# Edge pass of the graph attention: the fourth visit's segment sum and its accumulation are deferred into the next group's step, on TensorE and VectorE

A Trainium2 kernel in raw Bass, reviewed for correctness before it was run.

## The reference

~~~python
import numpy as np
import jax
import jax.numpy as jnp
def _softmax(x, axis=-1):
    return jax.nn.softmax(x, axis=axis)
def _gelu(x):
    return jax.nn.gelu(x, approximate=True)
def _silu(x):
    return jax.nn.silu(x)
def _sigmoid(x):
    return jax.nn.sigmoid(x)
def _layernorm(x, axis=-1, eps=1e-05):
    m = jnp.mean(x, axis=axis, keepdims=True)
    v = jnp.var(x, axis=axis, keepdims=True)
    return (x - m) / jnp.sqrt(v + eps)
def _scatter_add(tgt, idx, src, axis=0):
    return tgt.at[idx].add(src)
def _segment_sum(src, seg, n):
    return jax.ops.segment_sum(src, seg, n)
kernel_name = 'mk_gnn_ffn_d1_gnn_r16_d79496'
def setup_inputs(seed: int=0):
    np.random.seed(seed)
    _w = jnp.asarray
    def _rec_inputs():
        import jax
        import jax.numpy as jnp
        _gk = jax.random.key(seed)
        x = 7.22e-05 + 1 * jax.random.normal(jax.random.fold_in(_gk, 1), (3125, 256), jnp.float32)
        src = jax.random.randint(jax.random.fold_in(_gk, 2), (100000,), 0, 3125, jnp.int32)
        dst = jnp.minimum((3125 * jax.random.uniform(jax.random.fold_in(_gk, 3), (100000,)) ** 2.0).astype(jnp.int32), 49999)
        _o = jnp.argsort(dst, stable=True)
        src = src[_o]
        dst = dst[_o]
        return (x, src, dst)
    x, src, dst = _rec_inputs()
    def _L0_gnn_setup():
        import jax, jax.numpy as jnp
        import numpy as np
        import math
        N = 2048
        E = N * 16
        D = 256
        H = 8
        DH = 32
        TD = H * DH
        FFN = 1024
        L = 2
        EPS = 1e-05
        def _layernorm(x, g, b):
            mu = jnp.mean(x, axis=-1, keepdims=True)
            var = jnp.mean(jnp.square(x - mu), axis=-1, keepdims=True)
            return (x - mu) * jax.lax.rsqrt(var + EPS) * g + b
        key = jax.random.key(seed)
        ks = jax.random.split(key, 16)
        w = lambda k, *s: jax.random.normal(k, s, dtype=jnp.float32) * 0.02
        return {'x': jax.random.normal(ks[0], (N, D), dtype=jnp.float32), 'edge_index': jax.random.randint(ks[1], (2, E), 0, N, dtype=jnp.int64).astype(jnp.int32), 'w_in': w(ks[2], D, D), 'b_in': jnp.zeros((D,), jnp.float32), 'ln1_g': jnp.ones((L, D), jnp.float32), 'ln1_b': jnp.zeros((L, D), jnp.float32), 'ln2_g': jnp.ones((L, D), jnp.float32), 'ln2_b': jnp.zeros((L, D), jnp.float32), 'wq': w(ks[3], L, D, TD), 'bq': jnp.zeros((L, TD), jnp.float32), 'wk': w(ks[4], L, D, TD), 'bk': jnp.zeros((L, TD), jnp.float32), 'wv': w(ks[5], L, D, TD), 'bv': jnp.zeros((L, TD), jnp.float32), 'wo': w(ks[6], L, TD, D), 'bo': jnp.zeros((L, D), jnp.float32), 'w1': w(ks[7], L, D, FFN), 'b1': jnp.zeros((L, FFN), jnp.float32), 'w2': w(ks[8], L, FFN, D), 'b2': jnp.zeros((L, D), jnp.float32)}
    _L0_gnn_all = _L0_gnn_setup()
    _L0_gnn_in = {k: v for k, v in _L0_gnn_all.items() if k in ('w_in', 'b_in', 'ln1_g', 'ln1_b', 'ln2_g', 'ln2_b', 'wq', 'bq', 'wk', 'bk', 'wv', 'bv', 'wo', 'bo', 'w1', 'b1', 'w2', 'b2')}
    del _L0_gnn_all
    def _L0_ffn_setup():
        import math
        import jax, jax.numpy as jnp
        import numpy as np
        CAPACITY_FACTOR = 1.25
        TOP_K = 2
        LN_EPS = 1e-05
        def _layer_norm(x, gamma, beta):
            mu = jnp.mean(x, axis=-1, keepdims=True)
            var = jnp.var(x, axis=-1, keepdims=True)
            return (x - mu) * jax.lax.rsqrt(var + LN_EPS) * gamma + beta
        key = jax.random.key(seed)
        ks = jax.random.split(key, 4)
        B, S, D, F, E = (8, 256, 256, 512, 8)
        x = jax.random.normal(ks[0], (B, S, D), dtype=jnp.float32)
        Wr = jax.random.normal(ks[1], (D, E), dtype=jnp.float32) / np.sqrt(D)
        br = jnp.zeros((E,), jnp.float32)
        W1 = jax.random.normal(ks[2], (E, D, F), dtype=jnp.float32) / np.sqrt(D)
        b1 = jnp.zeros((E, F), jnp.float32)
        W2 = jax.random.normal(ks[3], (E, F, D), dtype=jnp.float32) / np.sqrt(F)
        b2 = jnp.zeros((E, D), jnp.float32)
        gamma = jnp.ones((D,), jnp.float32)
        beta = jnp.zeros((D,), jnp.float32)
        return {'x': x, 'Wr': Wr, 'br': br, 'W1': W1, 'b1': b1, 'W2': W2, 'b2': b2, 'gamma': gamma, 'beta': beta}
    _L0_ffn_all = _L0_ffn_setup()
    _L0_ffn_in = {k: v for k, v in _L0_ffn_all.items() if k in ('Wr', 'br', 'W1', 'b1', 'W2', 'b2', 'gamma', 'beta')}
    del _L0_ffn_all
    return {'x': x, 'src': src, 'dst': dst, 'L0_gnn_w_in': _L0_gnn_in['w_in'], 'L0_gnn_b_in': _L0_gnn_in['b_in'], 'L0_gnn_ln1_g': _L0_gnn_in['ln1_g'], 'L0_gnn_ln1_b': _L0_gnn_in['ln1_b'], 'L0_gnn_ln2_g': _L0_gnn_in['ln2_g'], 'L0_gnn_ln2_b': _L0_gnn_in['ln2_b'], 'L0_gnn_wq': _L0_gnn_in['wq'], 'L0_gnn_bq': _L0_gnn_in['bq'], 'L0_gnn_wk': _L0_gnn_in['wk'], 'L0_gnn_bk': _L0_gnn_in['bk'], 'L0_gnn_wv': _L0_gnn_in['wv'], 'L0_gnn_bv': _L0_gnn_in['bv'], 'L0_gnn_wo': _L0_gnn_in['wo'], 'L0_gnn_bo': _L0_gnn_in['bo'], 'L0_gnn_w1': _L0_gnn_in['w1'], 'L0_gnn_b1': _L0_gnn_in['b1'], 'L0_gnn_w2': _L0_gnn_in['w2'], 'L0_gnn_b2': _L0_gnn_in['b2'], 'L0_ffn_Wr': _L0_ffn_in['Wr'], 'L0_ffn_br': _L0_ffn_in['br'], 'L0_ffn_W1': _L0_ffn_in['W1'], 'L0_ffn_b1': _L0_ffn_in['b1'], 'L0_ffn_W2': _L0_ffn_in['W2'], 'L0_ffn_b2': _L0_ffn_in['b2'], 'L0_ffn_gamma': _L0_ffn_in['gamma'], 'L0_ffn_beta': _L0_ffn_in['beta']}
def reference(x, src, dst, L0_gnn_w_in, L0_gnn_b_in, L0_gnn_ln1_g, L0_gnn_ln1_b, L0_gnn_ln2_g, L0_gnn_ln2_b, L0_gnn_wq, L0_gnn_bq, L0_gnn_wk, L0_gnn_bk, L0_gnn_wv, L0_gnn_bv, L0_gnn_wo, L0_gnn_bo, L0_gnn_w1, L0_gnn_b1, L0_gnn_w2, L0_gnn_b2, L0_ffn_Wr, L0_ffn_br, L0_ffn_W1, L0_ffn_b1, L0_ffn_W2, L0_ffn_b2, L0_ffn_gamma, L0_ffn_beta):
    import jax
    import jax.numpy as jnp
    def _L0_gnn_ref(x, edge_index, w_in, b_in, ln1_g, ln1_b, ln2_g, ln2_b, wq, bq, wk, bk, wv, bv, wo, bo, w1, b1, w2, b2):
        import jax, jax.numpy as jnp
        import numpy as np
        import math
        N = 2048
        E = N * 16
        D = 256
        H = 8
        DH = 32
        TD = H * DH
        FFN = 1024
        L = 2
        EPS = 1e-05
        def _layernorm(x, g, b):
            mu = jnp.mean(x, axis=-1, keepdims=True)
            var = jnp.mean(jnp.square(x - mu), axis=-1, keepdims=True)
            return (x - mu) * jax.lax.rsqrt(var + EPS) * g + b
        n = x.shape[0]
        src0, dst0 = (edge_index[0], edge_index[1])
        deg = jax.ops.segment_sum(jnp.ones_like(src0, jnp.float32), dst0, num_segments=n)
        ar = jnp.arange(n, dtype=src0.dtype)
        src = jnp.concatenate([src0, ar])
        dst = jnp.concatenate([dst0, ar])
        h = x @ w_in + b_in
        scale = 1.0 / math.sqrt(DH)
        for l in range(L):
            xn = _layernorm(h, ln1_g[l], ln1_b[l])
            q = (xn @ wq[l] + bq[l]).reshape(n, H, DH)
            k = (xn @ wk[l] + bk[l]).reshape(n, H, DH)
            v = (xn @ wv[l] + bv[l]).reshape(n, H, DH)
            scores = jnp.einsum('ehd,ehd->eh', q[dst], k[src]) * scale
            m = jax.ops.segment_max(scores, dst, num_segments=n)
            ex = jnp.exp(scores - m[dst])
            z = jax.ops.segment_sum(ex, dst, num_segments=n)
            attn = ex / z[dst]
            agg = jax.ops.segment_sum(attn[:, :, None] * v[src], dst, num_segments=n)
            agg = jnp.where((deg > 0)[:, None, None], agg, 0.0)
            h = h + agg.reshape(n, TD) @ wo[l] + bo[l] * jnp.where(deg > 0, 1.0, 1.0)[:, None] * 0 + agg.reshape(n, TD) @ wo[l] * 0
            h = h - agg.reshape(n, TD) @ wo[l]
            h = h + (agg.reshape(n, TD) @ wo[l] + bo[l]) - bo[l] * 0
            xn2 = _layernorm(h, ln2_g[l], ln2_b[l])
            ffn = jax.nn.gelu(xn2 @ w1[l] + b1[l], approximate=False) @ w2[l] + b2[l]
            h = h + ffn
        return h
    def _L0_ffn_ref(x, Wr, br, W1, b1, W2, b2, gamma, beta):
        import math
        import jax, jax.numpy as jnp
        import numpy as np
        CAPACITY_FACTOR = 1.25
        TOP_K = 2
        LN_EPS = 1e-05
        def _layer_norm(x, gamma, beta):
            mu = jnp.mean(x, axis=-1, keepdims=True)
            var = jnp.var(x, axis=-1, keepdims=True)
            return (x - mu) * jax.lax.rsqrt(var + LN_EPS) * gamma + beta
        B, S, D = x.shape
        E = Wr.shape[1]
        N = B * S
        K = TOP_K
        logits = jnp.mean(x, axis=1) @ Wr + br
        routing_weights = jax.nn.softmax(logits, axis=-1)
        capacity = float(math.ceil(N * CAPACITY_FACTOR / E))
        expected_loads = routing_weights.sum(axis=0) * (N / B)
        scale = jnp.where(expected_loads > capacity, capacity / expected_loads, 1.0)
        routing_weights = jax.nn.softmax(routing_weights * scale, axis=-1)
        rw_tok = jnp.broadcast_to(routing_weights[:, None, :], (B, S, E)).reshape(N, E)
        top_w, top_i = jax.lax.top_k(rw_tok, K)
        top_w = jax.nn.softmax(top_w, axis=-1)
        xf = x.reshape(N, D)
        h = jax.nn.gelu(jnp.einsum('nd,edf->enf', xf, W1) + b1[:, None, :], approximate=False)
        y = jnp.einsum('enf,efd->end', h, W2) + b2[:, None, :]
        w_dense = jnp.zeros((N, E), x.dtype).at[jnp.arange(N)[:, None], top_i].add(top_w)
        out = jnp.einsum('ne,end->nd', w_dense, y).reshape(B, S, D)
        out = _layer_norm(out + x, gamma, beta)
        return out
    edge_index = jnp.stack([src, dst])
    x = x + _L0_gnn_ref(_layernorm(x, axis=-1), edge_index, L0_gnn_w_in, L0_gnn_b_in, L0_gnn_ln1_g, L0_gnn_ln1_b, L0_gnn_ln2_g, L0_gnn_ln2_b, L0_gnn_wq, L0_gnn_bq, L0_gnn_wk, L0_gnn_bk, L0_gnn_wv, L0_gnn_bv, L0_gnn_wo, L0_gnn_bo, L0_gnn_w1, L0_gnn_b1, L0_gnn_w2, L0_gnn_b2)
    x = x + _L0_ffn_ref(_layernorm(x, axis=-1)[None], L0_ffn_Wr, L0_ffn_br, L0_ffn_W1, L0_ffn_b1, L0_ffn_W2, L0_ffn_b2, L0_ffn_gamma, L0_ffn_beta)[0]
    return x
_drawn_inputs = setup_inputs
def setup_inputs(seed=0):
    import zlib
    import numpy as np
    out = dict(_drawn_inputs(seed))
    spreads = {'L0_gnn_b_in': (0.0, 0.1),
     'L0_gnn_ln1_g': (1.0, 0.6),
     'L0_gnn_ln1_b': (0.0, 0.534),
     'L0_gnn_ln2_g': (1.0, 0.2),
     'L0_gnn_ln2_b': (0.0, 0.49),
     'L0_gnn_bq': (0.0, 0.8),
     'L0_gnn_bk': (0.0, 0.8),
     'L0_gnn_bv': (0.0, 0.1),
     'L0_gnn_bo': (0.0, 0.1),
     'L0_gnn_b1': (0.0, 0.1),
     'L0_gnn_b2': (0.0, 0.1),
     'L0_ffn_br': (0.0, 0.1),
     'L0_ffn_b1': (0.0, 0.372),
     'L0_ffn_b2': (0.0, 0.1),
     'L0_ffn_gamma': (1.0, 0.2),
     'L0_ffn_beta': (0.0, 0.1)}
    factors = {'L0_gnn_wq': 8.0, 'L0_gnn_wk': 8.0}
    for name, (base, spread) in spreads.items():
        noise = np.random.default_rng([zlib.crc32(name.encode()), seed]).standard_normal(out[name].shape)
        drawn = base * np.exp(spread * noise) if base else spread * noise
        out[name] = jnp.asarray(drawn.astype(out[name].dtype))
    for name, factor in factors.items():
        out[name] = (out[name] * factor).astype(out[name].dtype)
    return out
~~~

## The kernel before

This version passed the check below.

Parts that the change does not touch are left out, as marked.

~~~python
from contextlib import ExitStack
import concourse.bass as bass
from concourse import mybir
ALU = mybir.AluOpType
ACT = mybir.ActivationFunctionType
AX = mybir.AxisListType
F32 = mybir.dt.float32
BF16 = mybir.dt.bfloat16
I32 = mybir.dt.int32
U32 = mybir.dt.uint32
N, D, E = 3125, 256, 100000
H, DH = 8, 32
LAYERS, FFN = 2, 1024
NEXP, FE, TOPK = 8, 512, 2
EPS = 1e-5
CAPACITY = float(-(-(N * 125) // (NEXP * 100)))
P = 128
TN = 125
NT = N // TN
BT = 5
NBATCH = NT // BT
BLK = 512
NBLK = -(-E // BLK)
CH = BLK // P
VG = 4
NG = -(-(NBLK + NT - 1) // VG)
NG += -(NG - 2) % 3
NV = NG * VG
GC = VG * CH
NC = NV * CH
HV = NV // 2
LB = NBLK // 2
BIG = 1e30
ROW = 2 * D
WOFF = D - 2 * H
WCOL = D + 2 * H
QC = D + H
SLOTS = 3
RING = SLOTS * GC * ROW
STEADY = (NG - 2) // SLOTS
USES = [len(range(s, NG, SLOTS)) for s in range(SLOTS)]
# ... lines 42 to 45 left out
class Steps:
# ... lines 47 to 52 left out
    def sync(self, eng, n=None):
        eng.wait_ge(self.sem, self.base + (self.n if n is None else n))
PASSES = {
    "in": ["norm", "turn", "proj", "norm", "turn", "qkv"],
# ... lines 57 to 62 left out
PREP_IND = 17
C_SP, C_ENDS, C_XY, C_DM, C_MU, C_ARG, C_SELF = 1, 5, 8, 10, 18, 21, 23
R_MEAN, R_E1, R_E2, R_E3, R_TOPW, R_WEIGHTS = 1, 4, 17, 38, 41, 46
W_STEPS = {"in": 7, "mid": 10, "last": 3}
H_STEPS = {"in": 5, "mid": 5, "last": 5, "moe": 0}
D_STEPS = {"in": 19, "mid": 24, "last": 16, "moe": 21}
def program(nc, A, out):
    ctx = ExitStack()
    with ctx, nc.allow_non_contiguous_dma(reason="index tables and columns of vectors, once"):
        def sb(name, shape, dt=F32):
            return ctx.enter_context(nc.sbuf_tensor(name, shape, dt))
        def sem(name):
            return ctx.enter_context(nc.semaphore(name))
        def scratch(name, shape, dt=F32):
            return nc.dram_tensor(name, shape, dt, kind="Internal").ap()
# ... lines 78 to 176 left out
        bank = [ctx.enter_context(nc.psum_tensor(f"bank{i}", [P, 512], F32)) for i in range(8)]
# ... lines 178 to 184 left out
        S = {n: sem(n) for n in (
# ... lines 186 to 192 left out
        PS = {k: {n: sem(f"{n}_{k}") for n in (
            "x_in", "x_late", "out_free", "head", "stat", "rs_ready", "rs_step", "dve", "tok", "turned", "evac", "mm", "bank_free", "up", "gelu", "kvc", "done")}
            for k in PASSES}
        CH_DVE, CH_PE, CH_ACT = 23, 5, 4
        W_TOTAL = {"in": 10, "mid": 26, "last": 34}
        PASS_NO = {"in": 0, "mid": 1, "last": 2, "moe": 3}
        b2_rows = x_in[0:1, 0:TOPK, :]
        MLP_CUT = ((0, 3 * TN), (3 * TN, 2 * TN))
        def tiles_of(engine, visit, n):
            _, t = nc.values_load_multi_w_load_instructions(
                t_row[0:1, bass.ds(visit, n)], engines=[engine], min_val=0, max_val=NT - 1,
                skip_runtime_bounds_check_because="t_row is a count cut off at NT - 1")
            return t
        def in_slots(eng, group, begun=False):
            if not begun:
                for k in range(SLOTS):
# ... lines 209 to 226 left out
        def _(sp):
# ... lines 228 to 236 left out
            for rows, col, pad in ((src_rows, o_load, fill_0), (dst_rows, o_load2, fill_m1)):
# ... lines 238 to 240 left out
                for at, k in ((E, n - BLK), (E + n - BLK, BLK)):
                    sp.dma_start(line[at:at + k].rearrange("(a e) -> a e", a=1), pad[:, 0:k].bitcast(I32)).then_inc(S["edges_copied"], 16)
            sp.wait_ge(S["keys"], 1)
            by_visit = "a (m p e) -> p (a m) e"
# ... lines 245 to 252 left out
            for hh in range(H):
                sp.dma_start(k_first[hh:hh + 1, :], firsts[0:1, :]).then_inc(S["lines_in"], 16)
                sp.dma_start(k_last[hh:hh + 1, :], firsts[P - 1:P, :]).then_inc(S["lines_in"], 16)
                sp.dma_start(a_f[hh:hh + 1, 0:NG], dl_line.rearrange("a (g e) -> (a e) g", e=GC * P)[0:1, :]).then_inc(S["lines_in"], 16)
            sp.wait_ge(S["penalties"], 1)
            sp.dma_start(pen_f[:, 0:NC * P].rearrange(by_visit, m=2, p=HV), b_pf).then_inc(S["lines_out"], 16)
# ... lines 259 to 286 left out
            def dense(kind):
# ... lines 288 to 291 left out
                def load_x(it):
                    sp.dma_start(x_in[:, :, :], rows(A["x"], it)).then_inc(s["x_late" if kind == "last" else "x_in"], 16)
                def load_h(it):
                    sp.dma_start(h_n[kind][:, :, :], rows(h_dram, it)).then_inc(s["x_in"], 16)
                def load_v(it):
                    sp.dma_start(own_v[:, :, :], rows(kv_in, it, D, ROW)).then_inc(s["x_in"], 16)
                def batch(it, last):
                    if not last:
# ... lines 300 to 338 left out
            def tables(layer, begin):
                def group(k, slot, first):
                    if not first:
                        hold(sp, S["agg"], k * VG + (layer * NV - (SLOTS - 1) * VG), S["sp_passed"])
                    t = S[f"tab{slot}"]
                    for hh in range(H):
                        sp.dma_start(pens[hh * GC:(hh + 1) * GC, slot, :, :],
                                     pen_lines[:, bass.ds(k * (GC * P), GC * P)].rearrange("a (c e) -> c a e", e=P)).then_inc(t, 16)
                    sp.dma_start(dt[:, slot, :], dl_line[:, bass.ds(k * (GC * P), GC * P)].to_broadcast([TN, GC * P])).then_inc(t, 16)
                if begin:
                    for k in range(SLOTS):
# ... lines 350 to 376 left out
            for i in range(TOPK):
                ex = sp.value_load(exp_ix[0:1, i:i + 1], min_val=0, max_val=NEXP - 1)
                sp.dma_start(w_up[:, :, i * FE:(i + 1) * FE], A["L0_ffn_W1"].rearrange("x (a p) n -> p (x a) n", p=P)[:, bass.ds(ex * 2, 2), :]).then_inc(r, 16)
                sp.dma_start(up_bias[:, i * f:(i + 1) * f], A["L0_ffn_b1"].rearrange("x (f p) -> p (x f)", p=P)[:, bass.ds(ex * f, f)]).then_inc(r, 16)
                sp.dma_start(w_down[:, i * f:(i + 1) * f, :], A["L0_ffn_W2"].rearrange("x (f p) n -> p (x f) n", p=P)[:, bass.ds(ex * f, f), :]).then_inc(r, 16)
                sp.dma_start(b2_rows[:, i, :], A["L0_ffn_b2"][bass.ds(ex, 1), :]).then_inc(r, 16)
            dense("moe")
        @block.gpsimd
        def _(pool):
# ... lines 386 to 395 left out
            for a, rows in enumerate((src_rows, dst_rows)):
                for m in range(2):
                    gps.indirect_dma_start(out=e_i[:, a, m, :].bitcast(I32), out_offset=None, in_=rows,
                                           in_offset=bass.IndirectOffsetOnAxis(ap=small[0:HV, 12 + m:13 + m].bitcast(U32), axis=0)).then_inc(S["rows_in"], 16)
            def dense(kind):
                s, n_norm = PS[kind], count(kind, "norm")
# ... lines 402 to 407 left out
            def gathers(layer):
                def group(k, slot, first):
                    if not first:
                        hold(pool, S["agg"], k * VG + (layer * NV - (SLOTS - 1) * VG - VG + 1), S["pool_passed"])
                    gps.tensor_copy(stage_ix[:, slot, :], src_ix[:, bass.ds(k * GC, GC)]).then_inc(S["ix_staged"], 1)
                    hold(pool, S["ix_staged"], k + (layer * NG + 1), S["pool_passed"])
                    for cc in range(GC):
                        if cc and cc % CH == 0 and not first:
                            hold(pool, S["agg"], k * VG + (layer * NV - SLOTS * VG + cc // CH + 1), S["pool_passed"])
                        gps.indirect_dma_start(out=chunk[:, slot, cc, :], out_offset=None, in_=table,
                                               in_offset=bass.IndirectOffsetOnAxis(ap=stage_ix[:, slot, cc:cc + 1], axis=0)).then_inc(gath[slot][cc // CH], 16)
                in_slots(pool, group)
            dense("in")
# ... lines 421 to 434 left out
        def _(pe):
# ... lines 436 to 448 left out
            mm.then_inc(S["turned_rows"], 1)
            ten.transpose(bank[0][0:H, 256:256 + P], lane_h[:, :], ident[:, :]).then_inc(S["turned_rows"], 1)
            def fold(kind):
                pe.wait_ge(S["w_in_dma"], 16 * W_TOTAL[kind])
# ... lines 453 to 462 left out
            def dense(kind):
# ... lines 464 to 467 left out
                FREE = [2, 3, 3, 4, 5]
                with pe.Fori(0, NBATCH) as it:
                    turn = used = kvc = 0
                    for stage in PASSES[kind]:
                        if stage == "turn":
                            for j in range(BT):
# ... lines 474 to 476 left out
                                for a in range(2):
                                    mm = ten.transpose(bank[j % 2][:, a * TN:(a + 1) * TN], tok[:, j, a * P:(a + 1) * P], ident[0:TN, 0:TN])
                                mm.then_inc(s["turned"], 1)
                            turn += BT
                        elif stage == "proj":
                            for j in range(BT):
                                pe.wait_ge(s["evac"], it * n_turn + turn - BT + j + 1)
                                pe.wait_ge(s["bank_free"], it * n_used + used + FREE[j])
                                o_ = bank[4 + j % 3][0:TN, 0:D]
                                ten.matmul(o_, ones[0:1, 0:TN], row_sq[:, :], start=True, stop=False)
                                for a in range(2):
                                    mm = ten.matmul(o_, tok_T[:, a, j * TN:(j + 1) * TN], w_sq[:, a, :], start=False, stop=(a == 1))
                                mm.then_inc(s["mm"], 1)
                            used += BT
                        elif stage == "mlp":
                            pe.wait_ge(s["evac"], it * n_turn + turn)
                            for n in range(n_mlp):
# ... lines 494 to 496 left out
                                for a in range(2):
                                    mm = ten.matmul(bank[n % 4][:, 0:cn], w_up[:, a, f * P:(f + 1) * P], tok_T[:, a, c0:c0 + cn], start=(a == 0), stop=(a == 1))
                                mm.then_inc(s["up"], 1)
                            pe.wait_ge(s["gelu"], it * n_mlp + n_mlp)
                            for j in range(BT):
                                pe.wait_ge(s["bank_free"], it * n_used + used + FREE[j])
                                o_ = bank[4 + j % 3][0:TN, 0:D]
                                ten.matmul(o_, ones[0:1, 0:TN], row_down[:, :], start=True, stop=False)
                                for f in range(FFN // P):
                                    mm = ten.matmul(o_, up_T[:, f, j * TN:(j + 1) * TN], w_down[:, f, :], start=False, stop=(f == FFN // P - 1))
                                mm.then_inc(s["mm"], 1)
                            used += BT
                        elif stage == "qkv":
                            for j in range(BT):
                                pe.wait_ge(s["evac"], it * n_turn + turn - BT + j + 1)
                                if j >= 2:
                                    pe.wait_ge(s["kvc"], it * BT + j - 1)
                                for c0, c1, b in ((0, 512, bank[4 + 2 * (j % 2)]), (512, 768, bank[5 + 2 * (j % 2)])):
                                    ten.matmul(b[0:TN, 0:c1 - c0], ones[0:1, 0:TN], row_qkv[:, c0:c1], start=True, stop=False)
                                    for a in range(2):
                                        mm = ten.matmul(b[0:TN, 0:c1 - c0], tok_T[:, a, j * TN:(j + 1) * TN], w_qkv[:, a, c0:c1], start=False, stop=(a == 1))
                                mm.then_inc(s["mm"], 1)
            def edges(layer):
                def queries(k, slot, t, pairs, first=False):
                    gk = k + layer * NG
                    if 0 in pairs:
                        pe.wait_ge(S["onehot"], gk + 1)
                        if not first:
                            pe.wait_ge(S["ss_copied"], gk)
                    for b in pairs:
                        if not (first and b < 2):
                            pe.wait_ge(S["q_used"], gk * (GC // 2) + b - 1)
                        for cc in (2 * b, 2 * b + 1):
                            hot = dt[:, slot, cc * P:(cc + 1) * P]
                            for p3 in range(3):
                                mm = ten.matmul(b_q[b % 2][:, cc % 2 * D:(cc % 2 + 1) * D], hot, qs[:, bass.ds(t[b // 2] * (3 * QC) + p3 * QC, D)], start=(p3 == 0), stop=(p3 == 2))
                            for p3 in range(3):
                                mm = ten.matmul(b_ss[:, cc * H:(cc + 1) * H], hot, qs[:, bass.ds(t[b // 2] * (3 * QC) + (p3 * QC + D), H)], start=(p3 == 0), stop=(p3 == 2))
                        mm.then_inc(S["q_ready"], 1)
                def turn_hot(k, slot, v, first):
                    if not (first and v == 0):
                        pe.wait_ge(S["hot_copied"], k * VG + (layer * NV + v))
                    for c4 in range(CH):
                        cc = v * CH + c4
                        mm = ten.transpose(hot_T[:, c4, 0:TN], dt[:, slot, cc * P:(cc + 1) * P], ident_b[0:TN, 0:TN])
                    mm.then_inc(S["hot_turned"], 1)
                def maxima(k, n):
                    pe.wait_ge(S["ch_dve"], (k + layer * NG) * CH_DVE + {1: C_SP, 2: C_ENDS, 3: C_XY}[n])
                    if n == 1:
                        mm = ten.transpose(b_ch[:, 0:P], sp_e[:, :, :].rearrange("p h c -> p (h c)"), ident[:, :])
                    elif n == 2:
                        mm = ten.matmul(b_ch[0:H, 128:160], lane_h[:, :], ends[:, :, :].rearrange("p a c -> p (a c)"), start=True, stop=True)
                    else:
                        mm = ten.matmul(b_ch[:, 160:192], lane_hT[:, :], flows, start=True, stop=True)
                    mm.then_inc(S["ch_pe"], 1)
                def step(k, slot, turn, first, left):
                    gk = k + layer * NG
                    first = first and layer == 0
                    if left:
                        t = tiles_of(mybir.EngineType.PE, (k + 1) * VG + 1, VG if left == 2 else VG - 1)
                        t1, t2 = (None,) + t[:VG - 1], t[VG - 1:]
                    def ahead(b):
                        if left:
                            queries(k + 1, (slot + 1) % SLOTS, t1, (b,))
                    def sums(v):
                        pe.wait_ge(S["hot_copied"], gk * VG + v + 1)
                        pe.wait_ge(S["w_ready"], gk * VG + v + 1)
                        if not (first and v < 2):
                            pe.wait_ge(S["agg_used"], gk * VG + v - 1)
                        for c4 in range(CH):
                            cc = v * CH + c4
                            mm = ten.matmul(b_acc[v % 2][0:TN, 0:WCOL], dhot[:, cc, :], chunk[:, slot, cc, WOFF:ROW], start=(c4 == 0), stop=(c4 == CH - 1))
                        mm.then_inc(S["agg"], 1)
                    turn_hot(k, slot, 0, first)
                    ahead(2)
                    pe.wait_ge(S["ch_dve"], gk * CH_DVE + C_MU)
                    ten.matmul(b_ch[0:TN, 192:192 + H], delta[:, :], r_diag[:, :], start=True, stop=True).then_inc(S["ch_pe"], 1)
                    ten.transpose(b_ch[:, 256:256 + P], f_lane[:, :], ident[:, :]).then_inc(S["ch_pe"], 1)
                    turn_hot(k, slot, 1, False)
                    ahead(3)
                    turn_hot(k, slot, 2, False)
                    ahead(4)
                    turn_hot(k, slot, 3, False)
                    ahead(5)
                    pe.wait_ge(S["ch_dve"], gk * CH_DVE + C_SELF)
                    sums(0)
                    ahead(6)
                    sums(1)
                    ahead(7)
                    sums(2)
                    if left == 2:
                        queries(k + 2, (slot + 2) % SLOTS, t2, (0,))
                    sums(3)
                    if left:
                        maxima(k + 1, 1)
                    if left == 2:
                        queries(k + 2, (slot + 2) % SLOTS, t2, (1,))
                    if left:
                        maxima(k + 1, 2)
                        maxima(k + 1, 3)
                queries(0, 0, tiles_of(mybir.EngineType.PE, 0, VG), range(GC // 2), layer == 0)
                maxima(0, 1)
                queries(1, 1, tiles_of(mybir.EngineType.PE, VG, 1), (0, 1))
                maxima(0, 2)
                maxima(0, 3)
                in_steps(pe, step)
            pe.wait_ge(S["prep_done"], 1)
            fold("in")
            pe.wait_ge(S["w_dve"], 1)
            dense("in")
            pe.wait_ge(S["pass_over"], 1)
            edges(0)
            fold("mid")
            pe.wait_ge(S["w_dve"], 2)
            dense("mid")
            pe.wait_ge(S["pass_over"], 2)
            edges(1)
            fold("last")
            pe.wait_ge(S["w_dve"], 3)
            dense("last")
            pe.wait_ge(S["pass_over"], 3)
            for a in range(2):
                for t in range(NT):
                    mm = ten.matmul(bank[0][:, a:a + 1], acc_t[:, t, a * P:(a + 1) * P], ones[0:TN, 0:1], start=(t == 0), stop=(t == NT - 1))
            mm.then_inc(S["route_pe"], 1)
            pe.wait_ge(S["route_dma"], 64)
            pe.wait_ge(S["route"], R_MEAN)
            for a in range(2):
                mm = ten.matmul(bank[1][0:1, 0:NEXP], small[:, a:a + 1], w_qkv[:, 0, a * NEXP:(a + 1) * NEXP], start=(a == 0), stop=(a == 1))
            mm.then_inc(S["route_pe"], 1)
            ten.matmul(bank[7][0:TN, :], ones[0:1, 0:TN], row_qkv[:, D:3 * D], start=True, stop=True).then_inc(S["route_pe"], 1)
            pe.wait_ge(S["route"], R_TOPW)
            ten.matmul(bank[2][:, 0:TOPK], ones[0:1, :], small[0:1, 62:64], start=True, stop=True).then_inc(S["route_pe"], 1)
            pe.wait_ge(S["route"], R_WEIGHTS)
            dense("moe")
        @block.scalar
        def _(act):
            def dense(kind):
                s = PS[kind]
                n_turn, n_mm = count(kind, "turn") * BT, count(kind, "proj", "mlp", "qkv") * BT
                n_mlp = FFN // P * 2
                with act.Fori(0, NBATCH) as it:
                    turn = mm = 0
                    for stage in PASSES[kind]:
# ... lines 641 to 650 left out
                        elif stage == "qkv":
                            act.wait_ge(s["out_free"], it + 1)
                            for j in range(BT):
# ... lines 654 to 656 left out
                                sca.activation(kv_b[:, j, 0:D], b0[0:TN, D:2 * D], ACT.Copy)
                                sca.activation(kv_b[:, j, D:ROW].rearrange("p (d h) -> p h d", h=H),
                                               b1[0:TN, 0:D].rearrange("p (h d) -> p h d", h=H), ACT.Copy).then_inc(s["kvc"], 1)
                        if stage in ("proj", "mlp"):
                            mm += BT
            def edges(layer):
                def copy_self(k, slot):
                    act.wait_ge(S["q_ready"], (k + layer * NG) * (GC // 2) + GC // 2)
                    sca.activation(ss_e[:, slot, :, :].rearrange("p h c -> p c h"), b_ss[:, 0:P].rearrange("p (c h) -> p c h", h=H), ACT.Copy).then_inc(S["ss_copied"], 1)
                def step(k, slot, turn, first, left):
                    gk = k + layer * NG
                    def copy_hot(v):
                        act.wait_ge(S["hot_turned"], gk * VG + v + 1)
                        sca.activation(dhot[:, v * CH:(v + 1) * CH, :], hot_T[:, :, 0:TN], ACT.Copy).then_inc(S["hot_copied"], 1)
                    c = S["ch_act"]
                    act.wait_ge(S["ch_dve"], gk * CH_DVE + C_DM)
                    sca.activation(m_new[:, 2:3], m_new[:, 1:2], ACT.Exp).then_inc(c, 1)
                    copy_hot(0)
                    copy_hot(1)
                    act.wait_ge(S["ch_dve"], gk * CH_DVE + C_ARG)
                    a0 = arg[:, 0, :].rearrange("p (h c) -> p c h", h=H)
                    if not (first and layer == 0):
                        act.wait_ge(S["w_ready"], gk * VG)
                    sca.activation(b_p[:, 0:P].rearrange("p (c h) -> p c h", h=H), a0, ACT.Exp).then_inc(c, 1)
                    sca.activation(chunk[:, slot, :, WOFF:WOFF + H], a0, ACT.Exp).then_inc(c, 1)
                    sca.activation(own_e[:, :], arg[:, 1, :], ACT.Exp).then_inc(c, 1)
                    copy_hot(2)
                    copy_hot(3)
                    if left == 2:
                        nn = (slot + 2) % SLOTS
                        act.wait_ge(S[f"tab{nn}"], turn(2) * ((H + 1) * 16) + (layer * USES[nn] + 1) * (H + 1) * 16)
                        sca.activation(dt[:, nn, :], dt[:, nn, :], ACT.Abs, bias=minus_p[0:TN, :]).then_inc(S["dl_abs"], 1)
                        act.wait_ge(S["dl_abs"], k + (layer * (NG - 2) + 1))
                        sca.activation(dt[:, nn, :], dt[:, nn, :], ACT.Relu, bias=ones[0:TN, 0:1], scale=-1.0).then_inc(S["onehot"], 1)
                    if left:
# ... lines 692 to 699 left out
            for n, (at, i_, w, b_) in enumerate(((R_E1, 8, NEXP, 58), (R_E2, 16, NEXP, 58), (R_E3, 60, TOPK, 58))):
                act.wait_ge(S["route"], at)
                sca.activation(small[0:1, i_:i_ + w], small[0:1, i_:i_ + w], ACT.Exp, bias=small[0:1, b_:b_ + 1]).then_inc(S["route_act"], 1)
            dense("moe")
        @block.vector
        def _(v):
# ... lines 706 to 801 left out
            def dense(kind):
# ... lines 803 to 847 left out
                def batch(it, last):
# ... lines 849 to 860 left out
                    for k, stage in enumerate(stages):
# ... lines 862 to 892 left out
                        elif stage == "qkv":
# ... lines 894 to 897 left out
                            st.sync(v)
                            q3 = qs[:, bass.ds(it * (BT * 3 * QC), BT * 3 * QC)].rearrange("p (j r c) -> p j r c", j=BT, r=3)
                            st.did(vec.tensor_copy(q3[:, :, 0, :], qf)); st.sync(v)
                            st.did(tt(qr, qf, q3[:, :, 0, :], ALU.subtract)); st.sync(v)
# ... lines 902 to 915 left out
                with v.Fori(0, NBATCH - 1) as it:
                    batch(it, False)
                batch(NBATCH - 1, True)
                v.sem_inc(S["pass_over"], 1)
            def edges(layer):
# ... lines 921 to 924 left out
                def scores(k, slot, turn, b):
                    gk = k + layer * NG
                    if b % 2 == 0:
                        v.wait_ge(gath[slot][b // 2], turn * (CH * 16) + (layer * USES[slot] + 1) * CH * 16)
                    v.wait_ge(S["q_ready"], gk * (GC // 2) + b + 1)
                    pair = chunk[:, slot, 2 * b:2 * b + 2, 0:D]
                    tt(pair, pair, b_q[b % 2][:, :].rearrange("p (c w) -> p c w", c=2), ALU.mult).then_inc(S["q_used"], 1)
                    if b % 2:
                        v.wait_ge(S["q_used"], gk * (GC // 2) + b + 1)
                        c0 = 2 * b - 2
                        vec.tensor_reduce(s_e[:, slot, :, c0:c0 + CH].rearrange("p h c -> p c h"),
                                          chunk[:, slot, c0:c0 + CH, 0:D].rearrange("p c (h d) -> p c h d", h=H), AX.X, ALU.add).then_inc(S["score"], 1)
                def pe(k, n):
                    v.wait_ge(S["ch_pe"], (k + layer * NG) * CH_PE + n)
                def scores_max(k, slot, st):
                    v.wait_ge(S["score"], (k + layer * NG) * VG + VG)
                    v.wait_ge(S["ss_copied"], k + (layer * NG + 1))
                    st.did(tt(sp_e[:, :, :], s_e[:, slot, :, :], ss_e[:, slot, :, :], ALU.max))
                    assert st.n == C_SP
                def in_chunks(k, slot, st):
                    pf, pb, sT = pens[:, slot, 0, :], pens[:, slot, 1, :], b_ch[:, 0:P]
                    pe(k, 1)
                    st.did(vec.tensor_tensor_scan(f_lane[:, 1:P], pf[:, 1:P], sT[:, 1:P], sT[:, 0:1], ALU.add, ALU.max))
                    st.did(vec.tensor_tensor_scan(b_lane[:, ::-1][:, 1:P], pb[:, ::-1][:, 1:P], sT[:, ::-1][:, 1:P], sT[:, P - 1:P], ALU.add, ALU.max))
                    st.sync(v)
                    st.did(ts(ends[:, 0, :], lane_c[:, 0, :], f_lane[:, P - 1:P], None, ALU.mult))
                    st.did(ts(ends[:, 1, :], lane_c[:, 0, :], b_lane[:, 0:1], None, ALU.mult))
                    assert st.n == C_ENDS
                    st.did(vec.tensor_copy(g_run[:, 0:1], g_run[:, GC:GC + 1]))
                def over_chunks(k, st):
                    st.sync(v)
                    pe(k, 2)
                    c0 = k * GC
                    st.did(vec.tensor_tensor_scan(g_run[:, 1:GC + 1], a_f[:, bass.ds(c0, GC)], b_ch[0:H, 128:128 + GC], g_run[:, 0:1], ALU.add, ALU.max))
                    st.did(vec.tensor_tensor_scan(h_run[:, 0:GC][:, ::-1], a_b[:, bass.ds(c0, GC)], b_ch[0:H, 128 + GC:128 + 2 * GC][:, ::-1], -BIG, ALU.add, ALU.max))
                    assert st.n == C_XY
                    st.sync(v)
                    st.did(tt(m_new[:, 0:1], h_run[:, 0:1], g_run[:, 0:1], ALU.max))
                    st.sync(v)
                    st.did(tt(m_new[:, 1:2], g_run[:, 0:1], m_new[:, 0:1], ALU.subtract))
                    assert st.n == C_DM
                def step(k, slot, turn, first, left):
                    gk = k + layer * NG
                    nxt = (slot + 1) % SLOTS
                    st = Steps(S["ch_dve"], gk * CH_DVE)
                    st.n = C_DM
                    head = Steps(S["ch_dve"], (gk + 1) * CH_DVE)
                    def do(ins):
                        st.did(ins)
                        st.sync(v)
                    def ahead(b):
                        if left:
                            scores(k + 1, nxt, turn(1), b)
                    def weigh(q):
                        val = chunk[:, slot, q * CH:(q + 1) * CH, D:ROW].rearrange("p c (d h) -> p c d h", h=H)
                        w = b_p[:, q * CH * H:(q + 1) * CH * H].rearrange("p (c a h) -> p c a h", c=CH, a=1).to_broadcast([P, CH, DH, H])
                        tt(val, val, w, ALU.mult).then_inc(S["w_ready"], 1)
                    def add(q, t):
                        v.wait_ge(S["agg"], gk * VG + q + 1)
                        if q == 0:
                            st.sync(v)
                        else:
                            v.wait_ge(S["agg_used"], gk * VG + q)
                        at = acc[:, bass.ds(t[q] * WCOL, WCOL)]
                        tt(at, at, b_acc[q % 2][0:TN, 0:WCOL], ALU.add).then_inc(S["agg_used"], 1)
                    pf, pb, sT = pens[:, slot, 0, :], pens[:, slot, 1, :], b_ch[:, 0:P]
                    st.did(ts(delta[:, :], iota_f[0:H, 0:TN], dl0[:, bass.ds(k, 1)], None, ALU.is_equal))
                    ahead(0)
                    pe(k, 3)
                    do(tt(xy_m[:, :, :], lane_c[:, :, :], b_ch[:, 160:192].rearrange("p (a c) -> p a c", a=2), ALU.mult))
                    do(vec.tensor_reduce(xy_l[:, :], xy_m[:, :, :], AX.X, ALU.add))
                    st.did(vec.tensor_tensor_scan(f_lane[:, :], pf, sT, xy_l[:, 0:1], ALU.add, ALU.max))
                    st.did(vec.tensor_tensor_scan(b_lane[:, ::-1], pb[:, ::-1], sT[:, ::-1], xy_l[:, 1:2], ALU.add, ALU.max))
                    v.wait_ge(S["ch_act"], gk * CH_ACT + 1)
                    do(ts(m_new[:, 3:4], m_new[:, 2:3], -1.0, None, ALU.add))
                    st.did(ts(r_diag[:, :], ident[0:H, 0:H], m_new[:, 3:4], None, ALU.mult))
                    st.did(tt(f_lane[:, :], f_lane[:, :], b_lane[:, :], ALU.max))
                    assert st.n == C_MU
                    ahead(1)
                    t = tiles_of(mybir.EngineType.DVE, k * VG, VG)
                    pe(k, 5)
                    st.did(ts(a_fac[:, :], b_ch[0:TN, 192:192 + H], 1.0, None, ALU.add))
                    mu = b_ch[:, 256:256 + P]
                    st.did(tt(arg[:, 0, :], s_e[:, slot, :, :].rearrange("p h c -> p (h c)"), mu, ALU.subtract))
                    st.did(tt(arg[:, 1, :], ss_e[:, slot, :, :].rearrange("p h c -> p (h c)"), mu, ALU.subtract))
                    assert st.n == C_ARG
                    st.sync(v, C_ARG - 2)
                    if not first:
                        v.wait_ge(S["agg_used"], gk * VG)
                    at = acc[:, bass.ds(t[0] * WCOL, WCOL)].rearrange("p (x h) -> p x h", h=H)
                    st.did(tt(at, at, a_fac[:, :].rearrange("p (a h) -> p a h", a=1).to_broadcast([TN, WCOL // H, H]), ALU.mult))
                    ahead(2)
                    ahead(3)
                    v.wait_ge(S["ch_act"], gk * CH_ACT + CH_ACT)
                    st.did(tt(chunk[:, slot, :, WOFF + H:WOFF + 2 * H], own_e[:, :].rearrange("p (h c) -> p c h", h=H),
                              last_col[:, bass.ds(k * GC, GC)].rearrange("p (c a) -> p c a", a=1).to_broadcast([P, GC, H]), ALU.mult))
                    assert st.n == C_SELF == CH_DVE
                    weigh(0)
                    ahead(4)
                    weigh(1)
                    ahead(5)
                    add(0, t)
                    weigh(2)
                    ahead(6)
                    add(1, t)
                    weigh(3)
                    ahead(7)
                    if left:
                        scores_max(k + 1, nxt, head)
                    add(2, t)
                    if left:
                        in_chunks(k + 1, nxt, head)
                    add(3, t)
                    if left:
                        over_chunks(k + 1, head)
                    else:
                        v.wait_ge(S["agg_used"], gk * VG + VG)
                onehot(0, 0, 0)
                onehot(1, 1, 0)
                es.did(vec.memset(acc[:, :], 0.0))
                es.did(vec.memset(g_run[:, GC:GC + 1], -BIG))
                es.sync(v)
                for b in range(GC // 2):
                    scores(0, 0, 0, b)
                head = Steps(S["ch_dve"], layer * NG * CH_DVE)
                scores_max(0, 0, head)
                in_chunks(0, 0, head)
                over_chunks(0, head)
                in_steps(v, step)
                v.sem_inc(S["edges_over"], 1)
            fold("in")
            dense("in")
            edges(0)
            fold("mid")
            dense("mid")
            edges(1)
            fold("last")
            dense("last")
            st = Steps(S["route"])
            def col(c, n=NEXP):
                return small[0:1, c:c + n]
            def softmax_top(x, e_no, n=NEXP):
                do(vec.tensor_reduce(col(58, 1), col(x, n), AX.X, ALU.max))
                do(ts(col(58, 1), col(58, 1), -1.0, None, ALU.mult))
                assert st.n == (R_E1, R_E2, R_E3)[e_no], (e_no, st.n)
                v.wait_ge(S["route_act"], e_no + 1)
                do(vec.tensor_reduce(col(59, 1), col(x, n), AX.X, ALU.add))
                do(vec.reciprocal(col(59, 1), col(59, 1)))
            v.wait_ge(S["route_pe"], 1)
            do(ts(small[:, 0:2], bank[0][:, 0:2], 1.0 / N, None, ALU.mult))
            assert st.n == R_MEAN
            v.wait_ge(S["route_pe"], 2)
            do(tt(col(8), bank[1][0:1, 0:NEXP], row_qkv[:, 0:NEXP], ALU.add))
            softmax_top(8, 0)
            do(ts(col(8), col(8), col(59, 1), None, ALU.mult))
            do(ts(col(16), col(8), float(N), None, ALU.mult))
            do(ts(col(24), col(16), CAPACITY, None, ALU.is_gt))
            do(ts(col(16), col(16), CAPACITY, None, ALU.max))
            do(vec.reciprocal(col(16), col(16)))
            do(ts(col(16), col(16), CAPACITY, -1.0, ALU.mult, ALU.add))
# ... lines 1085 to 1089 left out
            for i in range(TOPK):
                do(vec.tensor_reduce(col(60 + i, 1), col(16), AX.X, ALU.max))
                do(ts(col(24), col(16), col(60 + i, 1), None, ALU.is_equal))
                do(ts(col(32), col(24), -99.0, 99.0, ALU.mult, ALU.add))
# ... lines 1094 to 1112 left out
_INS = ["x", "src", "dst"] + [f"L0_gnn_{n}" for n in (
    "w_in", "b_in", "ln1_g", "ln1_b", "ln2_g", "ln2_b", "wq", "bq", "wk", "bk", "wv", "bv", "wo", "bo", "w1", "b1", "w2", "b2")] + [
    f"L0_ffn_{n}" for n in ("Wr", "br", "W1", "b1", "W2", "b2", "gamma", "beta")]
def kernel(**inputs):
    import numpy as _np
    import concourse.bacc as _bacc
    from concourse import mybir as _mybir
    from concourse.bass_utils import run_bass_kernel_spmd as _run
    nc = _bacc.Bacc("TRN2", target_bir_lowering=False, num_devices=1)
    arrays, args = {}, {}
    for name in _INS:
        a = _np.ascontiguousarray(inputs[name])
        arrays[f"in_{name}_dram"] = a
        args[name] = nc.dram_tensor(f"in_{name}_dram", a.shape, _mybir.dt.from_np(a.dtype), kind="ExternalInput").ap()
    out = nc.dram_tensor("out_0_dram", (N, D), _mybir.dt.float32, kind="ExternalOutput").ap()
# ... lines 1128 to 1131 left out
~~~

## The change

Each group of the edge loop ends with a critical chain in which the next group's running maxima pass back and forth between TensorE and VectorE. The change takes the group's last segment sum, `sums(k, slot, VG - 1)`, and its accumulation, `add(3, t)`, out of that chain. TensorE runs the sum at the head of the next step, and VectorE adds it after `ahead(1)` while it would otherwise wait for TensorE's reply. VectorE loads five tile numbers starting one visit earlier, and the last group of a layer still finishes its own sum and add.

~~~diff
--- before.py
+++ after.py
@@ -548,26 +548,29 @@
                         mm = ten.matmul(b_ch[0:H, 128:160], lane_h[:, :], ends[:, :, :].rearrange("p a c -> p (a c)"), start=True, stop=True)
                     else:
                         mm = ten.matmul(b_ch[:, 160:192], lane_hT[:, :], flows, start=True, stop=True)
                     mm.then_inc(S["ch_pe"], 1)
+                def sums(k, slot, v, first=False):
+                    gk = k + layer * NG
+                    pe.wait_ge(S["hot_copied"], gk * VG + v + 1)
+                    pe.wait_ge(S["w_ready"], gk * VG + v + 1)
+                    if not (first and v < 2):
+                        pe.wait_ge(S["agg_used"], gk * VG + v - 1)
+                    for c4 in range(CH):
+                        cc = v * CH + c4
+                        mm = ten.matmul(b_acc[v % 2][0:TN, 0:WCOL], dhot[:, cc, :], chunk[:, slot, cc, WOFF:ROW], start=(c4 == 0), stop=(c4 == CH - 1))
+                    mm.then_inc(S["agg"], 1)
                 def step(k, slot, turn, first, left):
                     gk = k + layer * NG
+                    if not first:
+                        sums(k - 1, (slot - 1) % SLOTS, VG - 1)
                     first = first and layer == 0
                     if left:
                         t = tiles_of(mybir.EngineType.PE, (k + 1) * VG + 1, VG if left == 2 else VG - 1)
                         t1, t2 = (None,) + t[:VG - 1], t[VG - 1:]
                     def ahead(b):
                         if left:
                             queries(k + 1, (slot + 1) % SLOTS, t1, (b,))
-                    def sums(v):
-                        pe.wait_ge(S["hot_copied"], gk * VG + v + 1)
-                        pe.wait_ge(S["w_ready"], gk * VG + v + 1)
-                        if not (first and v < 2):
-                            pe.wait_ge(S["agg_used"], gk * VG + v - 1)
-                        for c4 in range(CH):
-                            cc = v * CH + c4
-                            mm = ten.matmul(b_acc[v % 2][0:TN, 0:WCOL], dhot[:, cc, :], chunk[:, slot, cc, WOFF:ROW], start=(c4 == 0), stop=(c4 == CH - 1))
-                        mm.then_inc(S["agg"], 1)
                     turn_hot(k, slot, 0, first)
                     ahead(2)
                     pe.wait_ge(S["ch_dve"], gk * CH_DVE + C_MU)
                     ten.matmul(b_ch[0:TN, 192:192 + H], delta[:, :], r_diag[:, :], start=True, stop=True).then_inc(S["ch_pe"], 1)
@@ -578,23 +581,24 @@
                     ahead(4)
                     turn_hot(k, slot, 3, False)
                     ahead(5)
                     pe.wait_ge(S["ch_dve"], gk * CH_DVE + C_SELF)
-                    sums(0)
+                    sums(k, slot, 0, first)
                     ahead(6)
-                    sums(1)
+                    sums(k, slot, 1, first)
                     ahead(7)
-                    sums(2)
+                    sums(k, slot, 2)
                     if left == 2:
                         queries(k + 2, (slot + 2) % SLOTS, t2, (0,))
-                    sums(3)
                     if left:
                         maxima(k + 1, 1)
                     if left == 2:
                         queries(k + 2, (slot + 2) % SLOTS, t2, (1,))
                     if left:
                         maxima(k + 1, 2)
                         maxima(k + 1, 3)
+                    else:
+                        sums(k, slot, VG - 1)
                 queries(0, 0, tiles_of(mybir.EngineType.PE, 0, VG), range(GC // 2), layer == 0)
                 maxima(0, 1)
                 queries(1, 1, tiles_of(mybir.EngineType.PE, VG, 1), (0, 1))
                 maxima(0, 2)
@@ -984,9 +988,9 @@
                         if q == 0:
                             st.sync(v)
                         else:
                             v.wait_ge(S["agg_used"], gk * VG + q)
-                        at = acc[:, bass.ds(t[q] * WCOL, WCOL)]
+                        at = acc[:, bass.ds(t[max(q, 0)] * WCOL, WCOL)]
                         tt(at, at, b_acc[q % 2][0:TN, 0:WCOL], ALU.add).then_inc(S["agg_used"], 1)
                     pf, pb, sT = pens[:, slot, 0, :], pens[:, slot, 1, :], b_ch[:, 0:P]
                     st.did(ts(delta[:, :], iota_f[0:H, 0:TN], dl0[:, bass.ds(k, 1)], None, ALU.is_equal))
                     ahead(0)
@@ -1000,9 +1004,12 @@
                     st.did(ts(r_diag[:, :], ident[0:H, 0:H], m_new[:, 3:4], None, ALU.mult))
                     st.did(tt(f_lane[:, :], f_lane[:, :], b_lane[:, :], ALU.max))
                     assert st.n == C_MU
                     ahead(1)
-                    t = tiles_of(mybir.EngineType.DVE, k * VG, VG)
+                    t = tiles_of(mybir.EngineType.DVE, k * VG, VG) if first else tiles_of(mybir.EngineType.DVE, k * VG - 1, VG + 1)
+                    if not first:
+                        add(-1, t)
+                        t = t[1:]
                     pe(k, 5)
                     st.did(ts(a_fac[:, :], b_ch[0:TN, 192:192 + H], 1.0, None, ALU.add))
                     mu = b_ch[:, 256:256 + P]
                     st.did(tt(arg[:, 0, :], s_e[:, slot, :, :].rearrange("p h c -> p (h c)"), mu, ALU.subtract))
@@ -1033,12 +1040,12 @@
                         scores_max(k + 1, nxt, head)
                     add(2, t)
                     if left:
                         in_chunks(k + 1, nxt, head)
-                    add(3, t)
                     if left:
                         over_chunks(k + 1, head)
                     else:
+                        add(3, t)
                         v.wait_ge(S["agg_used"], gk * VG + VG)
                 onehot(0, 0, 0)
                 onehot(1, 1, 0)
                 es.did(vec.memset(acc[:, :], 0.0))
~~~

## The check

The check is the build for the chip, then a run in the instruction-level simulator with its race detector on. The run must end, and the outputs must be finite and agree with the reference within bounds. The ways it can end:

A. it passes
B. a data race: two accesses to the same memory (SBUF, PSUM or DRAM) that nothing orders, a PSUM bank conflict among them
C. a semaphore race: a wait that different increments can meet, or an increment or clear that is not ordered with a wait and can change what the wait sees
D. deadlock or hang: instructions wait on each other for ever, whether the build finds the cycle, the simulator stops, or the run times out
E. NaN or inf turns up in an output or on the way
F. wrong values: finite, but they differ from the reference by more than the check allows
G. a read of memory that was never written or still holds another tile's data, or an access out of bounds
H. the build refuses the kernel: no space, an operand or instruction that the hardware rules do not allow, or a check of the builder such as low-precision accumulation
I. the chip stops the program with an error

## The review, before the run

The numbers used here are NBLK = 196, NT = 25, NG = 56, NV = 224, three slots and 18 steady trips. `in_steps` is not shown. In the old code `turn_hot(k, slot, 0, first)` and the `agg_used` wait are only safe if `first` means k = 0, so that meaning is taken here.

**Order and count of `agg` (PE increments; DVE, SP and Pool wait).** Each group still gives four increments in visit order. Visits 0 to 2 run in step k. Visit 3 runs at the head of step k+1, or under `else: sums(k, slot, VG - 1)` in the last step. With q = -1, `v.wait_ge(S["agg"], gk * VG + q + 1)` waits for 4·gk, which is exactly the deferred sum. Layer 1 at k = 0 has `first` true on both engines, and layer 0's step 55 has already flushed. Safe.

**`b_acc` banks.** The deferred sum writes `b_acc[1]` after `agg_used` ≥ 4(gk-1)+2, so add(1) of that group has read the bank. `add(-1)` reads `b_acc[-1 % 2]`, which is also bank 1. `sums(k, slot, 1)` waits for 4·gk, which is `add(-1)`. `sums(k, slot, 0)` waits for 4·gk-1, which is the previous add(2). Safe.

**`acc`.** `add(-1)` waits for `agg_used` ≥ 4·gk-1. The rescale by `a_fac` still waits for `v.wait_ge(S["agg_used"], gk * VG)`, so the late add lands before the rescale even when both touch one tile. The arithmetic order on `acc` is unchanged.

**`dhot` (single buffer).** The deferred sum reads chunks 12 to 15. ACT overwrites them in `copy_hot(3)`, after `hot_turned` ≥ 4·gk+4. Those transposes follow the sum in PE program order, and matmuls complete in that order. The old code rested on the same ordering. Safe.

**`chunk`, `dt` and `pens` slots.** Group k+2 reuses slot (k-1)%3. Pool's last hold for it is 4(k+2)-12+4 = 4k, which is the deferred sum. SP's hold is 4(k+2)-8 = 4k. During step k, DVE and ACT write only slots k and k+1. Safe.

**Deadlock.** DVE blocks in `add(-1)` until PE reaches step k.
- To get there PE needs `C_SP`, `C_ENDS` and `C_XY` of group k, all given by DVE in step k-1, where `over_chunks` no longer has `add(3, t)` before it.
- It also needs `q_used` ≥ 8(k+1), given by `ahead(7)` of step k-1.
- The deferred sum needs `w_ready` and `hot_copied` at 4·gk, both reached in step k-1.
- PE's wait for `C_MU` is met before `add(-1)`, and `ahead(2)` and `ahead(3)` on PE need only DVE's `ahead(0)` and `ahead(1)`.
- ACT's one-hot for k+2 needs SP's hold at 4k, met at PE's step-k head and before PE queries k+2.

No cycle.

**Waits lost by moving `add(3)`.** `delta`, `r_diag` and `f_lane` are rewritten after `pe(k, 5)` or a later `ch_pe` wait. `sp_e` and `ends` are protected by `pe(k, 1)` and `pe(k, 2)`. `b_ch` is handed over only through `ch_dve` and `ch_pe`. `over_chunks` keeps its own `st.sync(v)`. Nothing relied on the old place.

**Indices.** `tiles_of(mybir.EngineType.DVE, k * VG - 1, VG + 1)` covers visits 3..7 at k = 1 and 219..223 at k = 55, inside 224. `t[max(q, 0)]` picks the earlier visit, and `t = t[1:]` restores the numbering. PE code already slices and concatenates `t` as a tuple. (slot-1)%3 gives slot 2 for k = 54, as group 53 used.

**Least trusted.** The five-value register load on VectorE deserves the least trust. The earlier loads shown were of 1, 3 or 4 values, and the last value is now unused except in the final step. A builder limit there would refuse the kernel. The hidden PSUM map comes second. `add(-1)` can now overlap `turn_hot` and the `b_q` and `b_ss` writes, which is clean only if `b_acc[1]` has its own bank. Eight named regions (`b_q`×2, `b_acc`×2, `b_ss`, `b_ch`, `b_p`, `hot_T`) fit eight banks one each.

Chances: A 86%, B 5%, C 1%, D 2%, E 0.5%, F 2%, G 0.5%, H 2.5%, I 0.5%.

Forecast: A

## The result

The version passed the check.

## Why

The pass agrees with a count over the four visits of each group. The numbers are 56 groups, VG = 4 and three slots, with gk = k + 56·layer.

**Every group's last sum runs exactly once.** On PE, `sums(k - 1, (slot - 1) % SLOTS, VG - 1)` stands under `if not first:` and above `first = first and layer == 0`. At layer 1, k = 0 it is therefore skipped. Group 55 of layer 0 had already been finished by `sums(k, slot, VG - 1)` in the `else:` branch. With the two lines swapped, layer 1 would begin with a 225th sum and every later `agg` wait would be one count early. DVE mirrors the split with `add(-1, t)` and the final `add(3, t)`.

**The thresholds still name the right event.** For q = -1, `v.wait_ge(S["agg"], gk * VG + q + 1)` is 4·gk, the deferred sum. `v.wait_ge(S["agg_used"], gk * VG + q)` is 4·gk - 1, the previous group's add(2). `b_acc[q % 2]` is bank 1, as for q = 3. PE's `sums(k, slot, 1, first)` refills that bank only at `agg_used` ≥ 4·gk, which is `add(-1)`.

**The tile index.** Five tile numbers are loaded from visit 4k - 1. `t[max(q, 0)]` takes the first of them, and `t = t[1:]` restores the numbering. Plain `t[q]` would be Python's `t[-1]`, the current group's last visit. The sum would then go into the wrong row tile wherever the two differ: finite, wrong values.

**The add precedes the rescale.** Visit 3 of group k - 1 and visit 0 of group k may share a tile. The product with `a_fac` waits at `v.wait_ge(S["agg_used"], gk * VG)`, which the late add satisfies. An add placed after it would leave that contribution without its correction factor.

**Buffers that now live longer.**
- `dhot` has one copy. The deferred sum reads chunks 12 to 15, and ACT rewrites them in `copy_hot(3)` only after `hot_turned` reaches 4·gk + 4. PE gives that count after the sum in program order. Had the sum been put behind `turn_hot(k, slot, 3, False)`, that count would no longer have covered it.
- Slot (k - 1) % 3 of `chunk` is refilled for group k + 2. Pool's hold before chunks 12 to 15 is at 4k within layer 0, and layer 1 adds NV = 224. That count is the deferred sum itself.
- During step k, DVE's `ahead` and ACT's exponentials write slots k + 1 and k, not k - 1.

**No cycle.** In step k - 1, DVE issues `weigh(3)`, `ahead(7)`, `scores_max`, `add(2, t)`, `in_chunks` and `over_chunks`. None of these needs the deferred sum any more. PE reaches the head of step k once its three `maxima` are issued, and there it finds `w_ready` at 4·gk. DVE's `add(-1)` then waits on work that PE issues before anything in step k needing DVE's later results.

**What the evidence does not settle.** `in_steps`, the helper `hold` behind SP's and Pool's waits on `agg`, and the PSUM map are in lines left out. That `first` means k = 0 is inferred from the old waits and fits the pass. No variant with any guard removed was run, so the slips named above are not run. Whether the change saves time is not run either.

## On a chip

The Trainium skill (PSUM — Partial Sum Buffer) says that two engines in one bank and quadrant at once raise an error and can return wrong data. `add(-1, t)` now reads `b_acc[1]` on VectorE while TensorE may be writing `hot_T`, `b_q`, `b_ss` or `b_ch`, so a chip run rests on `b_acc[1]` sharing a bank with none of them, which the printed lines do not show. The five-value register load and the gain in time are not run on a chip.

## The review in hindsight

The forecast was right. Its deciding step was to substitute q = -1 into both waits of `add` and obtain 4·gk and 4·gk - 1. It then matched `agg_used` at 4·gk to `b_acc[1]` and the rescale, and `agg` at 4k to Pool's and SP's holds. One line there was too wide: in step k ACT's one-hot does write `dt` slot (k + 2) % 3, which is slot (k - 1) % 3. That write waits for `tab`, which follows SP's hold at 4k, and the deferred sum does not read `dt`, so the conclusion stands. The deadlock part set PE's head-of-step sum against what DVE had already issued in step k - 1, which was the right pair of points to compare.

It closed the layer boundary by noting that `first` is true on both engines at layer 1, k = 0. The reason on PE is the order of two lines: the deferred sum is tested before `first` is narrowed to layer 0. Naming that would have made the argument tighter.

Its two least trusted places, the five-value load and the bank map, were fair to leave open because neither the builder's limit on such a load nor the bank map is printed. The count of eight named regions against eight banks shows that a clean layout is possible, not that it is the one used. The pass settles that the build accepted the load and that no conflict was reported.

## What to carry to other kernels

When work is moved from the end of one loop trip to the head of the next, put the new index, here -1, into every threshold, bank choice and list index, and check what each becomes. Check that every outer pass skips the deferred piece on its first trip and flushes it on its last, on each engine alike. Then recount the holds of every buffer that the deferred work reads or writes, since its life now reaches into the next trip. A VectorE update that must come before another VectorE instruction on the same data, such as an add before a rescale, still needs a wait or an explicit drain: the Trainium skill (VectorE: DVE Perf Modes) reports stale reads between consecutive Vector instructions without a semaphore.
